# A change to a kernel

A Trainium2 kernel in raw Bass. Each change is traced through the code before it is run; then its result is given, and at the end why.

## The inputs

From the reference program:

~~~python
kernel_name = 'mk_decoder_postln_d1_seqx_r4_8301c0'
~~~

The reference program's inputs, by name, type and shape:

~~~text
x: float32 [2, 1024, 256]
ctx_1024: float32 [2, 77, 256]
mask_SxS2_bf1: bool [1024, 77]
L0_attn_w_qkv: float32 [256, 768]
L0_attn_w_proj: float32 [256, 256]
L0_xattn_Wq: float32 [256, 256]
L0_xattn_bq: float32 [256]
L0_xattn_Wk: float32 [256, 256]
L0_xattn_bk: float32 [256]
L0_xattn_Wv: float32 [256, 256]
L0_xattn_bv: float32 [256]
L0_xattn_Wo: float32 [256, 256]
L0_xattn_bo: float32 [256]
L0_ffn_w1_w: float32 [1024, 256]
L0_ffn_w1_s: float32 [1024]
L0_ffn_w2_w: float32 [1024, 256]
L0_ffn_w2_s: float32 [1024]
L0_ffn_h1_w: float32 [1024, 1024]
L0_ffn_h1_s: float32 [1024]
L0_ffn_h2_w: float32 [1024, 1024]
L0_ffn_h2_s: float32 [1024]
L0_ffn_w3_w: float32 [256, 1024]
L0_ffn_w3_s: float32 [256]
~~~

## The kernel

This version passes the check below. Parts that the changes do not touch are left out, as marked.

~~~python
from contextlib import ExitStack
import numpy as np
import concourse.bass as bass
from concourse import mybir
F32 = mybir.dt.float32
F32R = mybir.dt.float32r
BF16 = mybir.dt.bfloat16
U8 = mybir.dt.uint8
U16 = mybir.dt.uint16
I32 = mybir.dt.int32
ALU = mybir.AluOpType
ACT = mybir.ActivationFunctionType
AXX = mybir.AxisListType.X
P = 128
BATCH, T, D, H, HID, CTX = 2, 1024, 256, 16, 1024, 77
DH = D // H
NT = T // P
KD = D // P
KH = HID // P
NP = H // 2
NG = H // 4
SLOT = 64
MROW = 3 * DH
VW = DH + 1
VROW = H * VW + 16
CP = CTX + 1
CHUNK = 512
NC = T // CHUNK
SCALE = DH ** -0.5
EPS = 1e-5
NEG = -3.0e38
V_LAG = (NT, 5)
CTX_SLOT = (5, 1)
QKBUF = 5
PIECES = 22
# ... lines 36 to 38 left out
CHECK_PARTS = ((0, 7), (7, 14), (14, PIECES))
SCRATCH_PARTS = ((0, 5), (5, 10), (10, 14), (14, 18), (18, PIECES))
UNITS = [(hh, qt, half) for qt in range(NT) for half in range(1 + qt // 4) for hh in (1, 0)]
NU = len(UNITS)
STEPS = [(g, c, kb) for g in range(NG) for c in range(NC) for kb in range(4 * c + 4)]
LAST = len(STEPS)
NS = LAST // NG
CHUNKS = [(g, c) for g, c, kb in STEPS if kb == 0]
CHUNK_END = [1 + max(s for s in range(LAST) if STEPS[s][:2] == gc) for gc in CHUNKS]
def on_diagonal(s):
# ... lines 49 to 86 stand in the diff
            {(0, t): t - NT // 2 for t in range(NT // 2, NT)} | {(1, t): XG * t + X_NORM for t in range(NT)}
    lags = {"yt": (0, 0), "proj": (1, 1), "xt": (3, 3), "q": (4, None)}
    return [(what, k, t) for what, lag in lags.items() for k, t in first if lag[k] is not None and first[k, t] + lag[k] == s]
PER = dict(
# ... lines 91 to 97 stand in the diff
    ln_rstd=2 * NT, ln_done=2 * NT, xt_mm=2 * NT, xt_evac=2 * NT, q_mm=NT, q_add=NT, bo_add=NT, x_lo=NT,
    q_hi=NT, q_lo=NT, xunit_mm=XN, xmax_red=XN, xsub=XN, xturn_mm=XN, xexp_done=XN, xav_done=XN, xy_evac=NT, xy_mm=NT, xy_norm=2 * NT,
# ... lines 100 to 105 left out
Y_BANK, R_BANK = 6, 7
QK_BANKS = ((2, 3), (0, 1))
# ... lines 108 to 114 stand in the diff
F_BANKS = (2, 3, 4, 5)
NORM_BANKS = {"yt": 0, "xt": 0, "proj": 1, "q": 1}
def norm_before(what, k, t):
    uses = [u for name, steps in (("S", S_END), ("X", X_END)) for s in range(steps) for which in (("yt", "proj"), ("xt", "q"))
# ... lines 119 to 122 left out
          for layer, m in [(w, m) for m in range(KH) for w in ("w1", "w2")] + [("h1", m) for m in range(KH)]
          + [("h2", m) for m in range(KH)] + [("w3", i) for i in range(4)]]
# ... lines 125 to 131 stand in the diff
    (0, 0, ("w1", "w2"), ("X", 0, FFN_STEP), ("X", 0, X_END - 1)),
    (0, 0, ("h1",), ("Q", 1, 0), ("Q", 1, 5)),
# ... lines 134 to 139 left out
    (1, 0, ("w1", "w2"), ("X", 1, FFN_STEP), ("X", 1, X_END - 1)),
    (1, 0, ("h1",), ("F", 1, 0), ("F", 1, 7)),
    (1, 0, ("h2",), ("F", 1, 8), ("F", 1, 15)),
    (1, 0, ("w3",), ("F", 1, 16), ("F", 1, 19)),
    (1, 1, ("w1", "w2"), ("F", 1, 20), ("F", 1, 35)),
    (1, 1, ("h1",), ("F", 1, 36), ("F", 1, 43)),
    (1, 1, ("h2",), ("F", 1, 44), ("F", 1, 51)),
    (1, 1, ("w3",), ("F", 1, 52), ("F", 1, 55)),
# ... lines 148 to 163 left out
for _q, _c, _layers, _a, _b in PLAN:
    _a, _b = SLOT_AT[_a], SLOT_AT[_b]
    _work = products_in_order([(n, (layer, m)) for n, (c, layer, m) in enumerate(GROUPS) if c == _c and layer in _layers])
    for _j, (n, i) in enumerate(_work):
        _k = max(_a + _j * (_b - _a + 1) // len(_work), F_DONE.get((_q, n - len(F_BANKS)), -1) + 1)
        F_MM[_k].append((_q, n, i))
        F_START.setdefault((_q, n), _k)
        F_DONE[_q, n] = _k
# ... lines 172 to 175 left out
def ring_uses(n):
    c, layer, m = GROUPS[n]
    pieces = {"w1": [m // 2], "w2": [m // 2], "h1": [PIECE_H[0] + m], "h2": [PIECE_H[1] + m],
              "w3": [PIECE_W3, PIECE_W3 + 1]}[layer]
    return [PIECES * c + i for i in pieces]
# ... lines 181 to 187 stand in the diff
def decoder_layer(nc, a):
    with ExitStack() as ctx:
# ... lines 190 to 211 left out
        low_sums = sb("low_sums", [P, PIECES], F32)
# ... lines 213 to 234 left out
        O_V, O_QK, O_STAGE, O_T = 0, 9216, 25600, 33792
# ... lines 236 to 238 left out
        qk_tok = both("qk_tok", [P, 2, NP, NT, 2 * DH], F32, O_QK)
        x_tok = both("x_tok", [P, NT, D], F32, O_T + 3 * 8192)
        stage = [[at(q, f"stage_{n}", [P, NT * 2, 4, DH], F32R, O_STAGE + 4096 * i) for i, n in enumerate("qk")] for q in range(BATCH)]
# ... lines 242 to 272 left out
        bank_pair = [ctx.enter_context(nc.psum_tensor(f"bank_pair{i}", [P, 2, CHUNK], F32)) for i in range(4)]
        bank = [bank_pair[i // 2][:, i % 2] for i in range(8)]
# ... lines 275 to 282 left out
        S = {n: sem(n) for n in PER}
        for n in "warm_mm check_act check_op flag_mm flag_set".split():
            S[n] = sem(n)
        L = dict(
            a=a, act_raw=act_raw, bank=bank, bank_pair=bank_pair, xprob=xprob, bias_v=bias_v, bias_o=bias_o, bk_t=bk_t, blocks=blocks, bq_t=bq_t, causal_bf=causal_bf,
# ... lines 288 to 290 left out
            minus_half=minus_half, ones=ones, out_done=out_done, prob=prob, qk_tok=qk_tok, xdiff=xdiff, xmax=xmax, xq_f=xq_f, xq_hl=xq_hl, recip=recip,
            resid=resid, resid_f=resid_f, ring=ring, ring_moved=ring_moved, ring_in=ring_in, rope_a=rope_a, rope_b=rope_b, rope_in=rope_in, rstd=rstd,
            scale_w3=scale_w3, scales=scales, scratch_in=scratch_in, set_dve=set_dve, set_pool=set_pool, silu_sb=silu_sb,
            sin_t=sin_t, stage=stage, stats=stats, tok=tok, turned=turned, v_sb=v_sb, var_eps=var_eps, vx=vx, w_in=w_in,
# ... lines 295 to 298 left out
def build_layer(block, L, S):
    a = L["a"]
    bank, ident, tok, turned, stage, prob = (L[k] for k in ("bank", "ident", "tok", "turned", "stage", "prob"))
    x_t, qk_tok, x_tok, v_sb, y_sb, vx = (L[k] for k in ("x_t", "qk_tok", "x_tok", "v_sb", "y_sb", "vx"))
# ... lines 303 to 311 left out
    A_BANK, Y, R = [bank[i] for i in A_BANKS], bank[Y_BANK], bank[R_BANK]
    S_BANK = [bank[i] for i in S_BANKS]
    def wait(eng, q, name, n):
        eng.wait_ge(S[name], PER[name] * q + n)
    def first_sequence_done(eng):
        wait(eng, 0, "x_lo", NT)
    def round_bank(n):
        return Y if n < EARLY and n % 2 else R
# ... lines 320 to 327 stand in the diff
    def score_bank(s, j):
        n = 4 * s + j
        if n >= LATE_SCORE:
            return bank[LATE_S_BANKS[(n - LATE_SCORE) % 4]]
# ... lines 332 to 334 left out
    def norm_bank(what):
        return bank[NORM_BANKS[what]][:, 0:D]
# ... lines 337 to 344 stand in the diff
        return bank[F_BANKS[n % len(F_BANKS)]]
    def ring_tile(r):
# ... lines 347 to 354 left out
    def _(sp):
        def load_tokens(q, i):
            sl = slice(CHUNK * i, CHUNK * (i + 1))
            sp.dma_start(x_t[q][:, :, sl], a["x_t"][q].rearrange("(k p) t -> p k t", p=P)[:, :, sl]).then_inc(S[f"x_t_in{i}"], 16)
        def load_w_qkv(i, sl):
            sp.dma_start(L["w_qkv"][:, :, sl], a["w_qkv"].rearrange("(k p) n -> p k n", p=P)[:, :, sl]).then_inc(L["w_qkv_in"][i], 16)
        def load_context(q):
            sp.dma_start(ctx_t[q][:], a["ctx_t"][q].rearrange("(k p) t -> p k t", p=P)).then_inc(S["ctx_in"], 16)
            for i, n in enumerate(("w_k", "w_v")):
                sp.dma_start(w_kv[q][:, i], a[n].rearrange("(k p) n -> p k n", p=P)).then_inc(S["ctx_in"], 16)
# ... lines 365 to 372 stand in the diff
                    row = SLOT * hh + MROW + r
# ... lines 374 to 380 stand in the diff
                    sp.dma_start(x_tok[q][:], a["x"][q].rearrange("(t p) n -> p t n", p=P)).then_inc(S["x_in"], 16)
                move_rows(q, p)
        def fill_ring(r):
            if r >= RING:
                wait(sp, 0, "f_mm", RING_LAST[r - RING] + 1)
            if RING_MOVED[r]:
                wait(sp, 1, "v_mm", NT)
            sp.dma_start(ring_tile(r)[:], a["scratch"][r % PIECES]).then_inc(ring_in[r % RING], 16)
        def fill_home(n):
            if n == 0:
                wait(sp, 0, "f_mm", len(GROUPS))
            sp.dma_start(home[n][:], a["scratch"][n]).then_inc(home_in, 16)
        def store(q, t):
            wait(sp, q, "o_done", t + 1)
            sp.dma_start(a["out"][q].rearrange("(t p) n -> p t n", p=P)[:, t, :], tok[q][:, t, :]).then_inc(out_done, 16)
        load_tokens(0, 0)
        load_w_qkv(0, slice(0, 2 * D))
        sp.dma_start(L["cos_t"][:], a["cos"]).then_inc(L["rope_in"], 16)
        sp.dma_start(L["sin_t"][:], a["sin"]).then_inc(L["rope_in"], 16)
        load_tokens(0, 1)
        load_w_qkv(1, slice(2 * D, 3 * D))
        sp.dma_start(L["xmask_u8"][:], a["mask"].rearrange("(t p) k -> p t k", p=P)).then_inc(L["mask_in"], 16)
        load_context(0)
        for dst, name in ((L["bias_o"], "bo"), (L["scale_w3"], "s3")):
            sp.dma_start(dst[:], a[name].rearrange("(o n) -> o n", o=1).to_broadcast([P, D])).then_inc(w_in, 16)
        for name in ("w_proj", "w_q", "w_o"):
            sp.dma_start(L[name][:], a[name].rearrange("(k p) n -> p k n", p=P)).then_inc(w_in, 16)
        for dst, name in ((scales, "scales"), (L["bq_t"], "bq_t"), (L["bk_t"], "bk_t"), (L["blocks"], "blocks")):
# ... lines 409 to 418 stand in the diff
        load_tokens(1, 0)
        load_tokens(1, 1)
# ... lines 421 to 423 left out
        for k, (stage_name, q, s) in enumerate(SLOTS):
            for r in RING_FILL[k]:
                fill_ring(r)
            if stage_name == "S":
                attention(1, s)
                if 4 <= s < 4 + PIECES:
# ... lines 430 to 437 left out
        sp.wait_ge(out_done, 16 * NT * BATCH)
    @block.tensor
    def _(pe):
        mm = pe.matmul
        def project_qk(q, t):
# ... lines 443 to 446 left out
            for k in range(KD):
                i = mm(bank[QK_BANKS[q][t % 2]][:], x_t[q][:, k, P * t:P * (t + 1)], L["w_qkv"][:, k, 0:2 * D], start=k == 0, stop=k == KD - 1)
            i.then_inc(S["qk_mm"], 1)
        def project_v(q, t):
# ... lines 451 to 454 left out
            elif V_BANKS[q] == CTX_BANKS[q]:
                wait(pe, q, "ctx_add", 2)
            for k in range(KD):
                i = mm(bank[V_BANKS[q][t % 2]][:, 0:D], x_t[q][:, k, P * t:P * (t + 1)], L["w_qkv"][:, k, 2 * D:3 * D], start=k == 0, stop=k == KD - 1)
            i.then_inc(S["v_mm"], 1)
        def project_ctx(q):
            wait(pe, q, "ctx_in", 64)
            k_bank, v_bank = (bank[i] for i in CTX_BANKS[q])
            for half in range(KD):
                for k in range(KD):
                    m = mm(k_bank[:, P * half:P * half + CTX], w_kv[q][:, 0, k, P * half:P * (half + 1)], ctx_t[q][:, k], start=k == 0, stop=k == KD - 1)
            m.then_inc(S["ctx_mm"], 1)
            for k in range(KD):
# ... lines 468 to 483 stand in the diff
                t = 4 * (i // 2) + j
# ... lines 485 to 495 stand in the diff
            hh, qt, half = UNITS[u]
            k0, k1 = CHUNK * half, min(CHUNK * (half + 1), P * (qt + 1))
            out, r = unit_bank(q, n), slice(SLOT * hh, SLOT * (hh + 1))
            mm(out[:, 0:k1 - k0], qkt(q, p, 0)[r, P * qt:P * (qt + 1)], qkt(q, p, 1)[r, k0:k1], start=True, stop=True).then_inc(S["max_mm"], 1)
        def rows(q, p):
            wait(pe, q, "max_op", 3 * (p + 1))
            out = use_round(q, ("rows", p, 0))
            src = max_split[:, p % 2].rearrange("p h r t -> p (h r t)").bitcast(F32)
            pe.transpose(out[0:32, 0:P], src, ident[:]).then_inc(S["round_mm"], 1)
        def y_turn(q, n):
# ... lines 506 to 509 left out
            m.then_inc(S["round_mm"], 1)
        def score(q, s, j):
# ... lines 512 to 517 left out
            if n == LATE_SCORE:
                wait(pe, q, "max_red", NU * NP)
            if n > LATE_SCORE:
# ... lines 521 to 523 left out
            elif j == 0 and q == 0:
                wait(pe, q, "max_red", 2 * NU)
# ... lines 526 to 530 left out
        def values(q, s):
# ... lines 532 to 534 left out
            if on_diagonal(s):
                wait(pe, q, "select_done", 4 * sum(on_diagonal(i) for i in range(s + 1)))
            n = CHUNKS.index((g, c))
            if s == 0:
                pe.wait_ge(*consumer(q, EARLY - 1))
                pe.wait_ge(*consumer(q, EARLY - 2))
# ... lines 541 to 554 left out
        def y_to_features(q, k, t):
# ... lines 556 to 558 left out
            elif t in (0, NT // 2):
                wait(pe, q, "y_norm", 16 if t else 14)
            if n == 0:
                wait(pe, q, "max_red", NU * NP)
# ... lines 563 to 598 left out
        def x_unit(q, n):
            t, first = n // XG, 2 * (n % XG)
            if n == 0:
# ... lines 602 to 604 left out
                wait(pe, q, "max_red", NU * NP)
# ... lines 606 to 613 left out
            for part, (of_q, of_k) in enumerate(((0, 0), (0, 1), (1, 0))):
                for i in range(2):
                    half, r = (first + i) // 2, slice(SLOT * i, SLOT * (i + 1))
# ... lines 617 to 627 left out
        def x_values(q, n):
            t, first = n // XG, 2 * (n % XG)
            wait(pe, q, "xexp_done", n + 1)
            if n == 0:
                wait(pe, q, "y_evac", 2 * NG)
# ... lines 633 to 639 left out
        def x_y_turn(q, t):
# ... lines 641 to 643 left out
            else:
                wait(pe, q, "y_norm", 4 * NG)
# ... lines 646 to 666 left out
        def f_product(q, n, i, exact):
# ... lines 668 to 679 left out
            if q == 1 and n == i == 0:
                pe.wait_ge(home_in, 16 * PIECES)
# ... lines 682 to 687 left out
            else:
                src = hid[q][int(layer == "h2")]
# ... lines 690 to 693 left out
                if layer == "w3":
                    o = mm(out[:, 0:D], view(src[part][:, k, P * m:P * (m + 1)]), view(tile_w3(f_weights(q, n, k // 4)[:], k), True),
                           start=i == 0, stop=i == last)
                else:
                    o = mm(out[:], view(tile_h(f_weights(q, n, 0)[:], k), True), view(src[part][:, k]), start=i == 0, stop=i == last)
            if i == last:
                o.then_inc(S["f_mm"], 1)
        def f_products(slot, exact, part=0, parts=1):
            if slot is None:
# ... lines 703 to 706 left out
        def projections(q, t, slot=None, exact=True):
            if t < NT:
                project_qk(q, t)
            f_products(slot, exact)
            if t == CTX_SLOT[q]:
                project_ctx(q)
# ... lines 713 to 732 stand in the diff
                if j % 2:
                    f_products(slot, exact, j // 2, 2)
            norm_products(q, "S", s, ("yt", "proj"))
            if 0 <= s - 1 < LAST:
                values(q, s - 1)
            norm_products(q, "S", s, ("xt", "q"))
        def cross_attention(q, s, slot=None, exact=True):
            if s < XN:
                x_unit(q, s)
            norm_products(q, "X", s, ("yt", "proj"))
# ... lines 743 to 749 left out
            norm_products(q, "X", s, ("xt", "q"))
        def from_the_branch(exact):
            for k, (stage_name, q, s) in enumerate(SLOTS):
                if stage_name == "Q":
                    if s == 0:
                        first_sequence_done(pe)
                    projections(q, s, k, exact)
                if stage_name == "S":
                    attention(q, s, k, exact)
                if stage_name == "X":
                    cross_attention(q, s, k, exact)
                if stage_name == "F":
# ... lines 762 to 764 left out
            m = pe.transpose(R[:, P * (i % 4):P * (i % 4 + 1)], ident[:], ident[:])
        m.then_inc(S["warm_mm"], 1)
# ... lines 767 to 774 stand in the diff
        mm(bank[FLAG_BANK][0:1, 0:1], low_max[:], L["ones"][:], start=True, stop=True).then_inc(S["flag_mm"], 1)
# ... lines 776 to 784 left out
                from_the_branch(exact=False)
# ... lines 786 to 793 stand in the diff
                if n == i:
# ... lines 795 to 798 left out
        def v_evac(q, t):
# ... lines 800 to 802 left out
            act.activation(v_sb[q][:, t, 0:H * VW].rearrange("p (h w) -> p h w", w=VW)[:, :, 0:DH],
                           bank[V_BANKS[q][t % 2]][:, 0:D].rearrange("p (h e) -> p h e", e=DH), ACT.Copy).then_inc(S["v_evac"], 1)
        def turn_evac(q, p, i):
# ... lines 806 to 808 left out
            evac_round(q, ("turn", p, i), qkt(q, p, i % 2)[:, c:c + CHUNK], "turn_evac")
        def rows_evac(q, p):
            if p >= 2:
                wait(act, q, f"rows_in{p % 2}", 64 * (p // 2))
            evac_round(q, ("rows", p, 0), max_rows[:, p % 2], "rows_evac", 32, P)
        def exps(q, s, heads):
# ... lines 815 to 818 left out
            for j in heads:
                wait(act, q, "score_mm", 4 * s + j + 1)
# ... lines 821 to 827 stand in the diff
            n = NT * k + t
# ... lines 829 to 831 left out
            else:
                wait(act, q, "score_mm", 4 * NS * (NG - 1))
# ... lines 834 to 858 left out
        def x_y_evac(q, t):
            wait(act, q, "xav_done", XG * (t + 1))
# ... lines 861 to 867 stand in the diff
                c, layer, m = GROUPS[n]
# ... lines 869 to 879 left out
        def projections(q, t):
# ... lines 881 to 894 stand in the diff
            for n in range(2 * NG):
                if CHUNK_END[n] == s and not BY_VECTOR[n]:
                    y_evac(q, n)
            for n in range(PIECES):
                if q == 0 and check_step(n) == s:
                    check_piece(n)
            norm_evacs(q, s)
        def cross_attention(q, s):
            for what, k, t in norm_stages("X", s):
# ... lines 904 to 909 left out
            for what, k, t in norm_stages("X", s):
# ... lines 911 to 913 left out
                    q_hi(q, t)
# ... lines 915 to 921 stand in the diff
            cross_attention(0, s)
        for k in range(END_SLOT):
            f_work(k)
            stage_name, q, s = SLOTS[k] if k < len(SLOTS) else ("F", 1, 0)
            if stage_name == "Q":
                projections(q, s)
            if stage_name == "S":
                attention(q, s)
            if stage_name == "X":
                cross_attention(q, s)
    @block.vector
    def _(dve):
        tt = dve.tensor_tensor
        def rope(q, t):
            wait(dve, q, "qk_mm", t + 1)
            if t >= 2:
                wait(dve, q, "rope_add", t - 1)
            x = bank[QK_BANKS[q][t % 2]][:].rearrange("p (h e) -> p h e", e=DH)
            ra, rb = (r[q][t % 2][:].rearrange("p (h e) -> p h e", e=DH) for r in (L["rope_a"], L["rope_b"]))
            cos, sin = (L[n][:, t].unsqueeze(1).to_broadcast([P, 2 * H, DH]) for n in ("cos_t", "sin_t"))
            h = DH // 2
            tt(ra, x, cos, ALU.mult).then_inc(S["rope_mul"], 1)
            tt(rb[:, :, 0:h], x[:, :, h:DH], sin[:, :, 0:h], ALU.mult).then_inc(S["rope_mul"], 1)
            tt(rb[:, :, h:DH], x[:, :, 0:h], sin[:, :, h:DH], ALU.mult).then_inc(S["rope_mul"], 1)
        def ctx_add(q):
            wait(dve, q, "ctx_in", 64)
            wait(dve, q, "ctx_mm", 1)
            k_bank, v_bank = (bank[i] for i in CTX_BANKS[q])
            tt(kx_f[q][:], k_bank[:, 0:KD * P].rearrange("p (a n) -> p a n", a=KD)[:, :, 0:CTX],
               L["bk_t"][:].unsqueeze(2).to_broadcast([P, KD, CTX]), ALU.add).then_inc(S["ctx_add"], 1)
            wait(dve, q, "ctx_mm", 2)
            tt(vx[0:CTX, 0:H * VW].rearrange("p (h w) -> p h w", w=VW)[:, :, 0:DH],
               v_bank[0:CTX, 0:D].rearrange("p (h e) -> p h e", e=DH),
               L["bias_v"][q][0:CTX].rearrange("p (h e) -> p h e", e=DH), ALU.add).then_inc(S["ctx_add"], 1)
            wait(dve, q, "ctx_add", 1)
# ... lines 957 to 978 stand in the diff
            wait(dve, q, "max_mm", n + 1)
            left = P * (qt + 1) - CHUNK * half
            out = unit_bank(q, n)
            dst = max_raw[:, p % 2, hh, half, qt:qt + 1]
            if left > CHUNK:
                dve.tensor_reduce(dst, out[:], AXX, ALU.max).then_inc(S["max_red"], 1)
            else:
                dve.tensor_tensor_reduce(out=out[:, 0:left], in0=out[:, 0:left], in1=L["causal_bf"][:, CHUNK - left:CHUNK],
# ... lines 987 to 1001 stand in the diff
            if n:
                wait(dve, q, "y_norm", 2 * n)
            dve.reciprocal(rc, y[:, :, :, DH:DH + 1]).then_inc(S["y_norm"], 1)
            wait(dve, q, "y_norm", 2 * n + 1)
            out = tok[q][:, 4 * c:4 * c + 4, 4 * DH * g:4 * DH * (g + 1)].rearrange("p i (j e) -> p i j e", e=DH)
            tt(out, y[:, :, :, 0:DH], rc.to_broadcast([P, 4, 4, DH]), ALU.mult).then_inc(S["y_norm"], 1)
        def x_y_norm(q, t):
            wait(dve, q, "xy_mm", t + 1)
            y = R[:].rearrange("p (h e) -> p h e", h=H)
            rc = recip[:].unsqueeze(2)
            if t:
                wait(dve, q, "xy_norm", 2 * t)
            else:
                wait(dve, q, "y_norm", 4 * NG)
            dve.reciprocal(rc, y[:, :, DH:DH + 1]).then_inc(S["xy_norm"], 1)
            wait(dve, q, "xy_norm", 2 * t + 1)
            tt(tok[q][:, t].rearrange("p (h e) -> p h e", e=DH), y[:, :, 0:DH], rc.to_broadcast([P, H, DH]), ALU.mult).then_inc(S["xy_norm"], 1)
# ... lines 1019 to 1023 left out
        def ln_finish(q, n, xr):
            dve.wait_ge(S["ln_rstd"], n + 1)
            dve.wait_ge(S["ln_aggr"], n + 1)
            dve.tensor_scalar(tok[q][:, n % NT], xr, mean_var[0][:, n % 2, 0:1], rstd[0][:, n % 2], ALU.subtract, ALU.mult).then_inc(S["ln_done"], 1)
        def residual(q, k, t):
# ... lines 1029 to 1039 left out
            else:
                tt(resid[q][t % 2][:], norm_bank("proj"), x_tok[q][:, t], ALU.add).then_inc(S["ln_add"], 1)
            ln_stats(n, resid[q][t % 2][:])
        def q_add(q, t):
            wait(dve, q, "q_mm", t + 1)
            tt(xq_f[q][:, :, P * t:P * (t + 1)], norm_bank("q").rearrange("p (a n) -> p a n", a=KD),
               L["bq_t"][:].unsqueeze(2).to_broadcast([P, KD, P]), ALU.add).then_inc(S["q_add"], 1)
        def x_softmax(q, n):
            src = x_units[:, :, 0:4 * CP].rearrange("p i (j k) -> p i j k", k=CP)[:, :, :, 0:CTX]
            wait(dve, q, "xunit_mm", n + 1)
            dve.tensor_reduce(xmax[:, n % 2], src, AXX, ALU.max).then_inc(S["xmax_red"], 1)
# ... lines 1051 to 1053 left out
            tt(xdiff[q][n % 3][:, :, :, 0:CTX], src, xmax[:, n % 2].unsqueeze(3).to_broadcast([P, 2, 4, CTX]), ALU.subtract).then_inc(S["xsub"], 1)
        def input_lo(q, t):
            wait(dve, q, "xt_evac", NT + t + 1)
            sl = slice(P * t, P * (t + 1))
            tt(x_hl[q][1][:, :, sl], norm_bank("xt").rearrange("p (k n) -> p k n", k=KD),
               x_hl[q][0][:, :, sl].bitcast(F32), ALU.subtract).then_inc(S["x_lo"], 1)
        def norm_work(q, stage_name, s, which=("proj", "rest")):
# ... lines 1061 to 1074 left out
        def out_stats(q, t, src):
# ... lines 1076 to 1078 left out
            tt(xr[:], src, L["scale_w3"][:], ALU.mult).then_inc(S["o_mul"], 1)
            dve.wait_ge(S["o_mul"], n + 1)
            tt(xr[:], xr[:], tok[q][:, t], ALU.add).then_inc(S["o_add"], 1)
# ... lines 1082 to 1085 left out
        def out_finish(q, t):
# ... lines 1087 to 1089 left out
            dve.tensor_scalar(tok[q][:, t], resid_f[q][t % 2][:], mean_var[1][:, t % 2, 0:1], rstd[1][:, t % 2], ALU.subtract, ALU.mult).then_inc(S["o_done"], 1)
# ... lines 1091 to 1118 left out
        def mask_bias():
            dve.wait_ge(L["mask_in"], 16)
            dve.wait_ge(set_dve, 1)
            dve.tensor_scalar(L["xmask_bias"][:, :, 0:CTX], L["xmask_u8"][:], 1.0, -NEG, ALU.subtract, ALU.mult).then_inc(set_dve, 1)
# ... lines 1123 to 1126 left out
        def projections(q, t):
            if t < NT:
                rope(q, t)
            if t == CTX_SLOT[q] + 1:
# ... lines 1131 to 1144 stand in the diff
                    y_norm(q, n)
                if CHUNK_END[n] == s and BY_VECTOR[n]:
                    y_evac(q, n)
            if q == 0 and s == MASK_STEP:
                mask_bias()
            if q == 0 and s == LAST:
                dve.wait_ge(S["check_act"], PIECES)
                dve.tensor_reduce(low_max[:], low_sums[:], AXX, ALU.max).then_inc(S["check_op"], 1)
                dve.wait_ge(S["check_op"], 1)
                dve.tensor_scalar(low_max[:], low_max[:], 1.0, None, ALU.min).then_inc(S["check_op"], 1)
            norm_work(q, "S", s, ("proj",))
            norm_finish(q, "S", s)
            norm_work(q, "S", s, ("rest",))
        def cross_attention(q, s):
            if s < XN:
                x_softmax(q, s)
            norm_finish(q, "X", s)
            norm_work(q, "X", s, ("proj",))
            if s >= XY and (s - XY) % XG == 0 and (s - XY) // XG < NT:
                x_y_norm(q, (s - XY) // XG)
            norm_work(q, "X", s, ("rest",))
# ... lines 1166 to 1174 stand in the diff
        for s in range(FFN_STEP):
            cross_attention(0, s)
        for k in range(END_SLOT):
            f_work(k)
            stage_name, q, s = SLOTS[k] if k < len(SLOTS) else ("F", 1, 0)
            if stage_name == "Q":
                projections(q, s)
            if stage_name == "S":
                attention(q, s)
            if stage_name == "X":
                cross_attention(q, s)
    @block.gpsimd
    def _(pool):
        pt = pool.tensor_tensor
        def fill(q):
            pool.memset(v_sb[q][:], 1.0).then_inc(S["filled"], 1)
            pool.memset(stage[q][0][:, :, 3].bitcast(F32), 0.0).then_inc(S["filled"], 1)
            pool.memset(stage[q][1][:, :, 3].bitcast(F32), -1.0).then_inc(S["filled"], 1)
        def rope_add(q, t):
            wait(pool, q, "rope_mul", 3 * (t + 1))
# ... lines 1195 to 1205 stand in the diff
            for j in range(4):
                wait(pool, q, "exp_done", 4 * s + j + 1)
                pr = prob[q][4 * (s % 2) + j][:, 0:P]
                pool.affine_select(out=pr, in_=pr, compare_op=ALU.is_ge, fill=0.0, base=0,
                                   pattern=[[1, P]], channel_multiplier=-1).then_inc(S["select_done"], 1)
        def split_max(q, p):
# ... lines 1212 to 1218 stand in the diff
        def ln_rstd(n):
            pool.wait_ge(S["ln_aggr"], n + 1)
# ... lines 1221 to 1224 left out
            pt(rstd[0][:, n % 2], var_eps[0][:, n % 2], L["minus_half"][:], ALU.pow).then_inc(S["ln_rstd"], 1)
        def out_rstd(n):
# ... lines 1227 to 1231 left out
            pt(rstd[1][:, n % 2], var_eps[1][:, n % 2], L["minus_half"][:], ALU.pow).then_inc(S["o_rstd"], 1)
        def f_work(slot):
            for q, n in F_AFTER[slot]:
# ... lines 1235 to 1237 left out
                elif layer != "w1":
                    r = 24 * c + 8 * LAYER_NUMBER[layer] + m
                    dst = hid[q][int(layer == "h1")]
                    wait(pool, q, "f_hi", r + 1)
                    pt(dst[1][:, m], act_raw[q][r % 3][:], dst[0][:, m].bitcast(F32), ALU.subtract).then_inc(S["f_lo"], 1)
        def context_blocks(q):
            wait(pool, q, "ctx_split", 2)
            pool.wait_ge(w_in, 16 * 9)
            for part in range(2):
                for half in range(KD):
                    pt(kx_blocks[part][:, half, :, 0:CTX], kx_hl[q][part][:, half].bitcast(F32).unsqueeze(1).to_broadcast([P, 4, CTX]),
                       L["blocks"][:].unsqueeze(2).to_broadcast([P, 4, CTX]), ALU.mult).then_inc(S["ctx_blocks"], 1)
        def projections(q, t):
            if t < NT:
                rope_add(q, t)
# ... lines 1253 to 1265 stand in the diff
            for what, k, t in norm_stages(stage_name, s):
                if what == "q":
                    wait(pool, q, "q_hi", t + 1)
                    sl = slice(P * t, P * (t + 1))
                    pt(xq_hl[q][1][:, :, sl], xq_f[q][:, :, sl], xq_hl[q][0][:, :, sl].bitcast(F32), ALU.subtract).then_inc(S["q_lo"], 1)
                if what == "proj":
                    ln_rstd(2 * NT * q + NT * k + t)
            for what, k, t in norm_stages(stage_name, s - 1):
                if what == "proj" and k == 0:
                    wait(pool, q, "ln_done", t + 1)
                    pt(x_tok[q][:, t], tok[q][:, t], L["bias_o"][:], ALU.add).then_inc(S["bo_add"], 1)
        def cross_attention(q, s):
            norm_work(q, "X", s)
# ... lines 1279 to 1289 left out
                               pattern=[[-1, P]], channel_multiplier=1).then_inc(set_pool, 1)
        last = L["causal_bf"][:, CHUNK - P:CHUNK]
# ... lines 1292 to 1300 stand in the diff
        for s in range(FFN_STEP):
            cross_attention(0, s)
        for k in range(END_SLOT):
            f_work(k)
            stage_name, q, s = SLOTS[k] if k < len(SLOTS) else ("F", 1, 0)
            if stage_name == "Q":
                projections(q, s)
            if stage_name == "S":
                attention(q, s)
            if stage_name == "X":
                cross_attention(q, s)
def rope_tables():
    half = DH // 2
    theta = (np.float32(1.0) / np.float32(10000.0) ** (np.arange(half, dtype=np.float32) / np.float32(half))).astype(np.float32)
# ... lines 1315 to 1317 left out
    sin[:, :half] *= -1
    return [np.ascontiguousarray(t.reshape(NT, P, DH).transpose(1, 0, 2)) for t in (cos, sin)]
# ... lines 1320 to 1324 left out
def kernel(**inputs):
# ... lines 1326 to 1330 left out
    arrays = {
# ... lines 1332 to 1337 left out
        "scales": np.stack([g[f"L0_ffn_{n}_s"].reshape(KH, P).T for n in ("w1", "w2", "h1", "h2")], axis=1),
        "blocks": (np.arange(P)[:, None] // DH % 4 == np.arange(4)).astype(np.float32),
# ... lines 1340 to 1352 left out
~~~

## The check

Each version is built for the chip and then run in the instruction-level simulator with its race detector on. The run must end, and the outputs must be finite and agree with the reference within bounds. A version can fail by a data race, a semaphore race, a deadlock, NaN or inf, wrong values, a read of memory that it has not written, or a refusal by the build. The simulator fills memory that was never written with NaN and refuses most reads of bytes that still belong to an earlier tile. The race detector takes semaphore waits and drains, with what follows from them, as order. Queue order serves between TensorE's matmuls and transposes, except in the row-tile case below; on another engine it does not order a compute instruction's write after an earlier compute instruction's read, whatever the distance. It also counts as data races, when nothing orders them, two engines on one PSUM bank and 32-partition quadrant, reads included; two matmuls from different row tiles of one tiling mode into one bank and quadrant; and two Pool instructions in which different Q7 cores both read or both write the same 16 partitions, the cores being counted from each operand's start partition. A wait on an engine's compute instruction covers its earlier compute instructions. Most reads of SBUF or PSUM bytes last written under another tensor's name are refused, padding included.

## Change 1, to the kernel above

~~~diff
--- before.py
+++ after.py
@@ -49,38 +49,51 @@
     return STEPS[s][2] >= 4 * STEPS[s][1]
 def pair_base(p):
     return NS * (p // 2) - (7 if p % 2 == 0 else 1)
-def stage_step(p):
-    return pair_base(p) - 13
-def turn_step(p, i):
+FIRST_STEP = (-11, pair_base(0) - 13)
+Q_STEP = FIRST_STEP[0] - (NT + V_LAG[0])
+STAGES = [[(Q_STEP + 4, 0, 0), (Q_STEP + 7, 1, 0), (Q_STEP + 9, 0, 1), (Q_STEP + 14, 1, 1)] +
+          [(pair_base(p) - 13, p, None) for p in range(2, NP)], [(pair_base(p) - 13, p, None) for p in range(NP)]]
+def stage_done(q, p, half):
+    return 2 * (1 + max(n for n, (s, pair, h) in enumerate(STAGES[q]) if pair == p and h in (half, None)))
+def turn_step(q, p, i):
+    if q == 0 and p < 2:
+        return ((Q_STEP + 6, Q_STEP + 6, Q_STEP + 12, Q_STEP + 13), (Q_STEP + 9, Q_STEP + 9, -11, -10))[p][i]
     return pair_base(p) - 12 + i
-def max_step(p, u):
+def max_step(q, p, u):
+    if q == 0 and p < 2:
+        return Q_STEP + 7 + 3 * p + u // 4 if u < 8 else -11 + 4 * p + (u - 8) // 4
     return pair_base(p) - 8 + u // 4
-def rows_step(p):
-    return pair_base(p) - 2
+def rows_step(q, p):
+    return max_step(q, p, NU - 1) + 1
 def y_step(n):
     return CHUNK_END[n] + 1
-FIRST_STEP = stage_step(0)
 FINAL_STEP = y_step(2 * NG - 1)
+UNIT_AT = [{pu: n for n, pu in enumerate(sorted(((p, u) for p in range(NP) for u in range(NU)), key=lambda pu: (max_step(q, *pu), pu)))}
+           for q in range(BATCH)]
 def check_step(n):
-    return FIRST_STEP + 4 + n * (-FIRST_STEP - 4) // PIECES
+    return FIRST_STEP[0] + n // 2
 MASK_STEP = LAST - NS // 2
 NORM_STEP = y_step(2 * NG - 2) + 1
 S_END = FINAL_STEP + 1
-ROUNDS = []
-for _s in range(FIRST_STEP, FINAL_STEP + 1):
-    ROUNDS += [("turn", p, i) for p in range(NP) for i in range(4) if turn_step(p, i) == _s]
-    ROUNDS += [("rows", p, 0) for p in range(NP) if rows_step(p) == _s]
-    ROUNDS += [("y", n, 0) for n in range(2 * NG) if y_step(n) == _s]
-    if _s == 0:
-        EARLY = len(ROUNDS)
-ROUND_AT = {r: n for n, r in enumerate(ROUNDS)}
+ROUNDS = [[], []]
+for _q in range(BATCH):
+    for _s in range(Q_STEP, FINAL_STEP + 1):
+        ROUNDS[_q] += [("turn", p, i) for p in range(NP) for i in range(4) if turn_step(_q, p, i) == _s]
+        ROUNDS[_q] += [("rows", p, 0) for p in range(NP) if rows_step(_q, p) == _s]
+        ROUNDS[_q] += [("y", n, 0) for n in range(2 * NG) if y_step(n) == _s]
+        if _s == 0:
+            EARLY = len(ROUNDS[_q])
+ROUND_AT = [{r: n for n, r in enumerate(rounds)} for rounds in ROUNDS]
+assert ROUNDS[0][EARLY:] == ROUNDS[1][EARLY:]
+def turns_done(q, p, i):
+    return sum(r[0] == "turn" for r in ROUNDS[q][:ROUND_AT[q]["turn", p, i] + 1])
 XG = NG // 2
 XN = NT * XG
 XTURN, XVALUES, XY = 1, 2, 2 * XG
 X_NORM = XY + 1
 FFN_STEP = XN + 1
 X_END = XG * (NT - 1) + X_NORM + 4
-LATE_SCORE = 4 * (1 + max(max_step(p, u) for p in range(NP) for u in range(NU)))
+LATE_SCORE = 4 * (1 + max(max_step(0, p, u) for p in range(NP) for u in range(NU)))
 BY_VECTOR = [4 * end > LATE_SCORE for end in CHUNK_END]
 def norm_stages(stage, s):
     first = {(0, t): NORM_STEP + t for t in range(NT // 2)} if stage == "S" else \
@@ -91,7 +104,7 @@
     x_t_in0=16, x_t_in1=16, ctx_in=64, x_in=16, rows_in0=64 * NG, rows_in1=64 * NG,
     filled=3, qk_mm=NT, v_mm=NT, rope_mul=3 * NT, rope_add=NT, v_evac=NT,
     ctx_mm=2, ctx_add=2, ctx_split=2, ctx_blocks=4,
-    stage_hi=2 * NP, stage_lo=2 * NP, round_mm=len(ROUNDS), turn_evac=4 * NP, rows_evac=NP, y_norm=4 * NG,
+    stage_hi=2 * len(STAGES[0]), stage_lo=2 * len(STAGES[0]), round_mm=len(ROUNDS[0]), turn_evac=4 * NP, rows_evac=NP, y_norm=4 * NG,
     max_mm=NU * NP, max_red=NU * NP, max_op=3 * NP, score_mm=4 * LAST, exp_done=4 * LAST,
     select_done=4 * sum(on_diagonal(s) for s in range(LAST)), av_done=LAST, y_evac=2 * NG,
     yt_mm=2 * NT, yt_evac=2 * NT, proj_mm=2 * NT, ln_add=2 * NT, ln_stats=2 * NT, ln_aggr=2 * NT, ln_eps=2 * NT,
@@ -108,7 +121,8 @@
 V_BANKS = ((4, 5), (6, 7))
 CTX_BANKS = ((0, 1), (6, 7))
 FLAG_BANK = 5
-FIRST_UNITS = (2 * NU, sum(max_step(p, u) < 0 for p in range(NP) for u in range(NU)))
+Q_UNITS = 16
+FIRST_UNITS = (2 * NU, sum(max_step(1, p, u) < 0 for p in range(NP) for u in range(NU)))
 SHARED = (6, 2)
 assert LATE_SCORE % len(S_BANKS) == 0
 XUNIT_PAIR, XTURN_PAIR = 1, 2
@@ -125,7 +139,7 @@
 PER_CHUNK = len(GROUPS) // NC
 ALONE = 56
 SLOTS = [("X", 0, s) for s in range(FFN_STEP, X_END)] + [("Q", 1, t) for t in range(NT + V_LAG[1])] + \
-        [("S", 1, s) for s in range(FIRST_STEP, S_END)] + [("X", 1, s) for s in range(X_END)] + [("F", 1, j) for j in range(ALONE)]
+        [("S", 1, s) for s in range(FIRST_STEP[1], S_END)] + [("X", 1, s) for s in range(X_END)] + [("F", 1, j) for j in range(ALONE)]
 SLOT_AT = {slot: n for n, slot in enumerate(SLOTS)}
 END_SLOT = len(SLOTS) + 4
 PLAN = [
@@ -181,7 +195,7 @@
 RING_LAST = [max(n for n in range(len(GROUPS)) if r in ring_uses(n)) for r in range(NC * PIECES)]
 RING_SLOT = [0 if r < RING else F_DONE[0, RING_LAST[r - RING]] + 1 for r in range(NC * PIECES)]
 RING_FILL = [[r for r in range(RING, NC * PIECES) if RING_SLOT[r] == k] for k in range(END_SLOT)]
-MOVED = SLOT_AT["S", 1, FIRST_STEP]
+MOVED = SLOT_AT["S", 1, FIRST_STEP[1]]
 RING_MOVED = [r % RING >= 2 and RING_SLOT[r] >= MOVED for r in range(NC * PIECES)]
 RING_LEFT = max(RING_LAST[r] for r in range(NC * PIECES) if r % RING >= 2 and not RING_MOVED[r])
 assert all(RING_SLOT[r] <= F_START[0, n] for n in range(len(GROUPS)) for r in ring_uses(n))
@@ -320,8 +334,12 @@
     def qkt(q, p, which):
         return turned[q][p % QKBUF][which]
     def unit_bank(q, n):
+        if q == 0 and n < Q_UNITS:
+            return bank[n % 2]
         return bank[n % SHARED[q]] if n < FIRST_UNITS[q] else A_BANK[n % len(A_BANKS)]
     def units_ahead(q, n):
+        if q == 0 and n < Q_UNITS + SHARED[0]:
+            return 2 if n < Q_UNITS else 4
         if n < FIRST_UNITS[q]:
             return SHARED[q]
         return 2 if q and n < FIRST_UNITS[q] + 2 else len(A_BANKS)
@@ -337,8 +355,8 @@
     def v_window(v, h):
         return v[:, VW * h:VW * h + 32]
     def consumer(q, n):
-        kind = ROUNDS[n][0]
-        count = sum(r[0] == kind for r in ROUNDS[:n + 1])
+        kind = ROUNDS[q][n][0]
+        count = sum(r[0] == kind for r in ROUNDS[q][:n + 1])
         name = {"turn": "turn_evac", "rows": "rows_evac", "y": "y_norm"}[kind]
         return S[name], PER[name] * q + count * (2 if kind == "y" else 1)
     def f_bank(n):
@@ -365,8 +383,8 @@
             sp.dma_start(L["bias_v"][q][:], a["bv"].rearrange("(o n) -> o n", o=1).to_broadcast([P, D])).then_inc(S["ctx_in"], 16)
         def move_rows(q, p):
             wait(sp, q, "rows_evac", p + 1)
-            wait(sp, q, "turn_evac", 4 * p + 4)
-            wait(sp, q, "max_mm", NU * (p + 1))
+            wait(sp, q, "turn_evac", turns_done(q, p, 3))
+            wait(sp, q, "max_mm", UNIT_AT[q][p, NU - 1] + 1)
             for hh in range(2):
                 for r in range(2):
                     q0 = 16 * hh + 8 * r
@@ -374,7 +392,7 @@
                     sp.dma_start(qkt(q, p, 0)[row:row + 1, :].bitcast(F32), max_rows[q0:q0 + 8, p % 2, :].bitcast(F32)).then_inc(S[f"rows_in{p % 2}"], 16)
         def attention(q, s):
             for p in range(NP):
-                if rows_step(p) != s:
+                if rows_step(q, p) != s:
                     continue
                 if p == 6:
                     wait(sp, q, "score_mm", 4 * NS * 2)
@@ -409,10 +427,10 @@
             sp.dma_start(dst[:], a[name]).then_inc(w_in, 16)
         for part, (i, j) in enumerate(CHECK_PARTS):
             sp.dma_start(checked[:, i:j], a["w_ffn"][i:j].rearrange("i p n -> p i n")).then_inc(L["check_in"][part], 16)
-        for s in range(FIRST_STEP, S_END):
+        for s in range(FIRST_STEP[0], S_END):
             attention(0, s)
             for n, (i, j) in enumerate(SCRATCH_PARTS):
-                if s == rows_step(2 + n):
+                if s == rows_step(0, 2 + n):
                     sp.dma_start(a["scratch"][i:j], a["w_ffn"][i:j]).then_inc(L["scratch_in"], 16)
         sp.wait_ge(S["check_act"], PIECES)
         sp.wait_ge(L["scratch_in"], 16 * len(SCRATCH_PARTS))
@@ -468,16 +486,16 @@
                 m = mm(v_bank[0:CTX, 0:D], ctx_t[q][:, k], w_kv[q][:, 1, k], start=k == 0, stop=k == KD - 1)
             m.then_inc(S["ctx_mm"], 1)
         def use_round(q, key):
-            n = ROUND_AT[key]
+            n = ROUND_AT[q][key]
             if n >= 1 and n >= EARLY:
                 pe.wait_ge(*consumer(q, n - 1))
             if 2 <= n <= EARLY:
                 pe.wait_ge(*consumer(q, n - 2))
             return round_bank(n)
         def turn(q, p, i):
-            if i == 0:
-                wait(pe, q, "stage_hi", 2 * (p + 1))
-                wait(pe, q, "stage_lo", 2 * (p + 1))
+            if i % 2 == 0:
+                wait(pe, q, "stage_hi", stage_done(q, p, i // 2))
+                wait(pe, q, "stage_lo", stage_done(q, p, i // 2))
             out = use_round(q, ("turn", p, i))
             st = stage[q][i % 2][:].bitcast(F32)
             for j in range(4):
@@ -485,11 +503,13 @@
                 m = pe.transpose(out[:, P * j:P * (j + 1)], st[:, 2 * t:2 * t + 2].rearrange("p h a e -> p (h a e)"), ident[:])
             m.then_inc(S["round_mm"], 1)
         def max_unit(q, p, u):
-            n = NU * p + u
+            n = UNIT_AT[q][p, u]
+            if n == 0:
+                wait(pe, q, "ctx_add", 2)
             if u == 0:
-                wait(pe, q, "turn_evac", 4 * p + 2)
+                wait(pe, q, "turn_evac", turns_done(q, p, 1))
             if UNITS[u][1] == 4 and UNITS[u - 1][1] == 3:
-                wait(pe, q, "turn_evac", 4 * (p + 1))
+                wait(pe, q, "turn_evac", turns_done(q, p, 3))
             ahead = units_ahead(q, n)
             if n >= ahead:
                 wait(pe, q, "max_red", n - ahead + 1)
@@ -713,20 +733,20 @@
             if t >= V_LAG[q]:
                 project_v(q, t - V_LAG[q])
         def attention(q, s, slot=None, exact=True):
-            if s == FIRST_STEP:
+            if s == FIRST_STEP[q]:
                 wait(pe, q, "v_evac", NT)
                 wait(pe, q, "rope_mul", 3 * NT)
                 wait(pe, q, "ctx_add", 2)
-            units = [(p, u) for p in range(NP) for u in range(NU) if max_step(p, u) == s]
+            units = [(p, u) for p in range(NP) for u in range(NU) if max_step(q, p, u) == s]
             for j in range(4):
                 if 0 <= s < LAST:
                     score(q, s, j)
                 for unit in units[j:j + 1]:
                     max_unit(q, *unit)
-                for kind, i, k in ROUNDS:
-                    if kind == "turn" and j == 1 and turn_step(i, k) == s:
+                for kind, i, k in ROUNDS[q]:
+                    if kind == "turn" and j == 1 and turn_step(q, i, k) == s:
                         turn(q, i, k)
-                    if kind == "rows" and j == 1 and rows_step(i) == s:
+                    if kind == "rows" and j == 1 and rows_step(q, i) == s:
                         rows(q, i)
                     if kind == "y" and j == 3 and y_step(i) == s:
                         y_turn(q, i)
@@ -767,8 +787,9 @@
         pe.wait_ge(L["w_qkv_in"][0], 16)
         for t in range(NT + V_LAG[0]):
             projections(0, t)
+            attention(0, Q_STEP + t)
         pe.wait_ge(w_in, 16 * 9)
-        for s in range(FIRST_STEP, S_END):
+        for s in range(FIRST_STEP[0], S_END):
             attention(0, s)
         pe.wait_ge(S["check_op"], 2)
         wait(pe, 0, "exp_done", 4 * LAST)
@@ -786,8 +807,8 @@
     @block.scalar
     def _(act):
         def evac_round(q, key, out, name, rows=P, columns=CHUNK):
-            wait(act, q, "round_mm", ROUND_AT[key] + 1)
-            src = round_bank(ROUND_AT[key])[0:rows, 0:columns]
+            wait(act, q, "round_mm", ROUND_AT[q][key] + 1)
+            src = round_bank(ROUND_AT[q][key])[0:rows, 0:columns]
             act.activation(out, src, ACT.Copy).then_inc(S[name], 1)
         def check_piece(n):
             for part, (i, j) in enumerate(CHECK_PARTS):
@@ -821,7 +842,7 @@
                 act.activation(prob[q][4 * (s % 2) + j][:, 0:n], score_bank(s, j)[:, 0:n], ACT.Exp, scale=SCALE).then_inc(S["exp_done"], 1)
         def y_evac(q, n):
             if n:
-                wait(act, q, "round_mm", ROUND_AT[("y", n - 1, 0)] + 1)
+                wait(act, q, "round_mm", ROUND_AT[q][("y", n - 1, 0)] + 1)
             wait(act, q, "av_done", CHUNK_END[n])
             act.activation(y_sb[q][:], Y[:], ACT.Copy).then_inc(S["y_evac"], 1)
         def yt_evac(q, k, t):
@@ -861,7 +882,7 @@
             if t:
                 wait(act, q, "xy_mm", t)
             else:
-                wait(act, q, "round_mm", len(ROUNDS))
+                wait(act, q, "round_mm", len(ROUNDS[q]))
             act.activation(y_sb[q][:], Y[:], ACT.Copy).then_inc(S["xy_evac"], 1)
         def f_work(slot):
             for q, n in F_AFTER[slot]:
@@ -881,14 +902,14 @@
             if 0 <= t - V_LAG[q] < NT:
                 v_evac(q, t - V_LAG[q])
         def attention(q, s):
-            if s == FIRST_STEP:
+            if s == FIRST_STEP[q]:
                 wait(act, q, "rope_add", NT)
             if 0 <= s < LAST:
                 exps(q, s, (0, 1))
-            for kind, i, j in ROUNDS:
-                if kind == "turn" and turn_step(i, j) == s:
+            for kind, i, j in ROUNDS[q]:
+                if kind == "turn" and turn_step(q, i, j) == s:
                     turn_evac(q, i, j)
-                if kind == "rows" and rows_step(i) == s:
+                if kind == "rows" and rows_step(q, i) == s:
                     rows_evac(q, i)
             if 0 <= s < LAST:
                 exps(q, s, (2, 3))
@@ -915,7 +936,8 @@
         act.wait_ge(set_pool, 11)
         for t in range(NT + V_LAG[0]):
             projections(0, t)
-        for s in range(FIRST_STEP, S_END):
+            attention(0, Q_STEP + t)
+        for s in range(FIRST_STEP[0], S_END):
             attention(0, s)
         act.wait_ge(S["check_act"], PIECES)
         for s in range(FFN_STEP):
@@ -957,22 +979,24 @@
             dve.tensor_copy(kx_hl[q][0][:], kx_f[q][:]).then_inc(S["ctx_split"], 1)
             wait(dve, q, "ctx_split", 1)
             tt(kx_hl[q][1][:], kx_f[q][:], kx_hl[q][0][:].bitcast(F32), ALU.subtract).then_inc(S["ctx_split"], 1)
-        def stage_hi(q, p):
+        def stage_hi(q, n):
+            step, p, half = STAGES[q][n]
+            t0, t1 = (0, NT) if half is None else (NT // 2 * half, NT // 2 * (half + 1))
             if p == 0:
-                wait(dve, q, "rope_add", NT)
+                wait(dve, q, "rope_add", t1)
                 wait(dve, q, "filled", 3)
             else:
-                wait(dve, q, "round_mm", ROUND_AT[("turn", p - 1, 3)] + 1)
+                wait(dve, q, "round_mm", ROUND_AT[q][("turn", p - 1, 3 if half is None else 2 * half + 1)] + 1)
             for i in range(2):
-                src = qk_tok[q][:, i, p].rearrange("p t (h e) -> p (t h) e", h=2).unsqueeze(2).to_broadcast([P, 2 * NT, 2, DH])
-                dst = stage[q][i][:, :, 0:3 if i else 2:2 if i else 1]
+                src = qk_tok[q][:, i, p, t0:t1].rearrange("p t (h e) -> p (t h) e", h=2).unsqueeze(2).to_broadcast([P, 2 * (t1 - t0), 2, DH])
+                dst = stage[q][i][:, 2 * t0:2 * t1, 0:3 if i else 2:2 if i else 1]
                 dve.tensor_copy(dst, src).then_inc(S["stage_hi"], 1)
-            for i in range(2) if p == 0 else ():
-                wait(dve, q, "stage_hi", i + 1)
-                src = qk_tok[q][:, i, p].rearrange("p t (h e) -> p (t h) e", h=2)
-                tt(stage[q][i][:, :, 1 if i else 2], src, stage[q][i][:, :, 0].bitcast(F32), ALU.subtract).then_inc(S["stage_lo"], 1)
+            for i in range(2) if n == 0 else ():
+                wait(dve, q, "stage_hi", 2 * n + i + 1)
+                src = qk_tok[q][:, i, p, t0:t1].rearrange("p t (h e) -> p (t h) e", h=2)
+                tt(stage[q][i][:, 2 * t0:2 * t1, 1 if i else 2], src, stage[q][i][:, 2 * t0:2 * t1, 0].bitcast(F32), ALU.subtract).then_inc(S["stage_lo"], 1)
         def reduce_unit(q, p, u):
-            n = NU * p + u
+            n = UNIT_AT[q][p, u]
             hh, qt, half = UNITS[u]
             if u == 0 and p >= 2:
                 wait(dve, q, "max_op", 3 * (p - 1))
@@ -987,15 +1011,15 @@
                                          scale=1.0, scalar=NEG, op0=ALU.add, op1=ALU.max, accum_out=dst).then_inc(S["max_red"], 1)
         def join_max(q, p):
             raw_max = max_raw[:, p % 2]
-            wait(dve, q, "max_red", NU * (p + 1))
+            wait(dve, q, "max_red", UNIT_AT[q][p, NU - 1] + 1)
             tt(raw_max[:, :, 0, 4:NT], raw_max[:, :, 0, 4:NT], raw_max[:, :, 1, 4:NT], ALU.max).then_inc(S["max_op"], 1)
         def y_evac(q, n):
-            wait(dve, q, "round_mm", ROUND_AT[("y", n - 1, 0)] + 1)
+            wait(dve, q, "round_mm", ROUND_AT[q][("y", n - 1, 0)] + 1)
             wait(dve, q, "y_evac", n)
             wait(dve, q, "av_done", CHUNK_END[n])
             dve.tensor_copy(y_sb[q][:], Y[:]).then_inc(S["y_evac"], 1)
         def y_norm(q, n):
-            wait(dve, q, "round_mm", ROUND_AT[("y", n, 0)] + 1)
+            wait(dve, q, "round_mm", ROUND_AT[q][("y", n, 0)] + 1)
             g, c = CHUNKS[n]
             y = R[:].rearrange("p (i j e) -> p i j e", i=4, j=4)
             rc = recip[:].rearrange("p (i j o) -> p i j o", i=4, j=4)
@@ -1131,14 +1155,14 @@
                 dve.wait_ge(w_in, 16 * 9)
                 ctx_add(q)
         def attention(q, s):
-            for p in range(NP):
-                if stage_step(p) == s:
-                    stage_hi(q, p)
+            for n, (step, p, half) in enumerate(STAGES[q]):
+                if step == s:
+                    stage_hi(q, n)
             for p in range(NP):
                 for u in range(NU):
-                    if max_step(p, u) == s:
+                    if max_step(q, p, u) == s:
                         reduce_unit(q, p, u)
-                if max_step(p, NU - 1) == s:
+                if max_step(q, p, NU - 1) == s:
                     join_max(q, p)
             for n in range(2 * NG):
                 if y_step(n) == s:
@@ -1166,9 +1190,11 @@
         dve.memset(L["xmask_bias"][:], 0.0).then_inc(set_dve, 1)
         dve.wait_ge(L["rope_in"], 16 * 2)
         dve.wait_ge(set_pool, 11)
-        for t in range(NT):
-            projections(0, t)
-        for s in range(FIRST_STEP, S_END):
+        for t in range(NT + V_LAG[0]):
+            if t < NT:
+                projections(0, t)
+            attention(0, Q_STEP + t)
+        for s in range(FIRST_STEP[0], S_END):
             attention(0, s)
         dve.wait_ge(S["flag_mm"], 1)
         dve.tensor_copy(low_any[:], bank[FLAG_BANK][0:1, 0:1]).then_inc(S["flag_set"], 1)
@@ -1195,11 +1221,13 @@
             out = qk_tok[q][:, :, :, t].rearrange("p a b e -> p (a b) e")
             ra, rb = (r[q][t % 2][:].rearrange("p (a e) -> p a e", a=2 * NP) for r in (L["rope_a"], L["rope_b"]))
             pt(out, ra, rb, ALU.add).then_inc(S["rope_add"], 1)
-        def stage_lo(q, p):
+        def stage_lo(q, n):
+            step, p, half = STAGES[q][n]
+            t0, t1 = (0, NT) if half is None else (NT // 2 * half, NT // 2 * (half + 1))
             for i in range(2):
-                wait(pool, q, "stage_hi", 2 * p + i + 1)
-                src = qk_tok[q][:, i, p].rearrange("p t (h e) -> p (t h) e", h=2)
-                pt(stage[q][i][:, :, 1 if i else 2], src, stage[q][i][:, :, 0].bitcast(F32), ALU.subtract).then_inc(S["stage_lo"], 1)
+                wait(pool, q, "stage_hi", 2 * n + i + 1)
+                src = qk_tok[q][:, i, p, t0:t1].rearrange("p t (h e) -> p (t h) e", h=2)
+                pt(stage[q][i][:, 2 * t0:2 * t1, 1 if i else 2], src, stage[q][i][:, 2 * t0:2 * t1, 0].bitcast(F32), ALU.subtract).then_inc(S["stage_lo"], 1)
         def select(q, s):
             if not on_diagonal(s):
                 return
@@ -1212,7 +1240,7 @@
             raw_max, sp = max_raw[:, p % 2], max_split[:, p % 2]
             wait(pool, q, "max_op", 3 * p + 1)
             if p >= 2:
-                wait(pool, q, "round_mm", ROUND_AT[("rows", p - 2, 0)] + 1)
+                wait(pool, q, "round_mm", ROUND_AT[q][("rows", p - 2, 0)] + 1)
             pool.tensor_copy(sp[:, :, 0], raw_max[:, :, 0]).then_inc(S["max_op"], 1)
             wait(pool, q, "max_op", 3 * p + 2)
             pt(sp[:, :, 1], raw_max[:, :, 0], sp[:, :, 0].bitcast(F32), ALU.subtract).then_inc(S["max_op"], 1)
@@ -1253,13 +1281,13 @@
             if t == NT:
                 context_blocks(q)
         def attention(q, s):
-            for p in range(1, NP):
-                if stage_step(p) == s:
-                    stage_lo(q, p)
+            for n, (step, p, half) in enumerate(STAGES[q]):
+                if step == s and n:
+                    stage_lo(q, n)
             if 0 <= s < LAST:
                 select(q, s)
             for p in range(NP):
-                if max_step(p, NU - 1) == s:
+                if max_step(q, p, NU - 1) == s:
                     split_max(q, p)
             norm_work(q, "S", s)
         def norm_work(q, stage_name, s):
@@ -1292,9 +1320,11 @@
         pool.affine_select(out=last, in_=last, compare_op=ALU.is_ge, fill=NEG, base=0,
                            pattern=[[-1, P]], channel_multiplier=1).then_inc(set_pool, 1)
         fill(0)
-        for t in range(NT + 1):
-            projections(0, t)
-        for s in range(FIRST_STEP, S_END):
+        for t in range(NT + V_LAG[0]):
+            if t <= NT:
+                projections(0, t)
+            attention(0, Q_STEP + t)
+        for s in range(FIRST_STEP[0], S_END):
             attention(0, s)
         pool.wait_ge(S["check_act"], PIECES)
         fill(1)
~~~

### Trace

1. Hunks in order.
   - Step tables: `FIRST_STEP=(-11,-20)`, `Q_STEP=-27`, `STAGES`, per-sequence turn/max/rows steps, `UNIT_AT`, `ROUNDS[q]`, `check_step`.
   - `PER`: `stage_hi`, `stage_lo`, `round_mm` sizes. `Q_UNITS=16`, `FIRST_UNITS`, `SLOTS`, `MOVED`.
   - `unit_bank`/`units_ahead`: banks 0,1 for the first 16 units of sequence 0.
   - `consumer`, `move_rows`, SP loop start, scratch steps.
   - PE: `use_round`, `turn` and `max_unit` waits, attention interleaved with projections.
   - ACT: evacuations by `ROUND_AT[q]`, interleaving.
   - DVE: half staging, `reduce_unit`, `join_max`, interleaving.
   - Pool: `stage_lo` by n, `split_max`, interleaving.

2. Constants. NU=24, NS=12, LAST=48; `pair_base` is -7, -1, 5, 11 and so on. For q=0, t=0..15 runs steps -27..-12. Stages: (-23,p0,half 0), (-20,p1,0), (-18,p0,1), (-13,p1,1), then -8 for p2 and onward: 10 entries. q=1 has 8. `PER["stage_hi"]=20`, and sequence 0 makes 2x10 increments, so the q=1 base of 20 is exact. For `stage_lo`, DVE makes 2 (n=0) and Pool 18: also 20.

3. Unit schedule, q=0: p0 u0-7 at -20,-19; p1 u0-7 at -17,-16; p0 u8-23 at -11..-8; p1 u8-23 at -7..-4; p2 at -3..2; p3 at 3..8. PE takes only `units[j:j+1]`, four per step. Could a step hold more and drop some? No two pairs share a step, and each has four. UNIT_AT gives 0-7, 8-15, 16-31, 32-47, 48 on. DVE walks p then u at equal steps, the same order, so `max_red` counts match.

4. Rounds, q=0: turns (0,0),(0,1) at -21; (1,0),(1,1) at -18; (0,2) -15; (0,3) -14; (1,2) -11; (1,3) -10; (2,0) and rows 0 at -7; (2,1)..(2,3) -6..-4; rows 1 at -3; (3,0) -1; (3,1) 0. That is 16 = EARLY. For q=1: 4+4+1+4+1+2 = 16 as well. The assertion holds and total lengths agree. PE and ACT walk this list in the same order.

5. PSUM banks in the projection phase. QK uses 2,3; V uses 4,5; context 0,1; rounds 6,7; early units 0,1. Do units meet the context? `project_ctx` is at t=5, DVE `ctx_add` at t=6, the first unit at t=7 with `if n == 0: wait(pe, q, "ctx_add", 2)`, which covers DVE's reads of both banks. Rounds alternate R and Y; n=2 waits for consumer 0, n=3 for consumer 1.

6. Bank handover at n=16. Ahead is 4 for n=16..21. n=16, 17 take banks 4,5, after `v_evac` NT at -11. n=18 takes bank 0, waits `max_red` 15, and its last user was n=14: exact. n=19 takes bank 1, waits 16, last user n=15: exact. n=20, 21 take banks 2,3 after `rope_mul` 24. n=22 returns to bank 4 with ahead 6, waits 17, covering n=16. At n=48 the old A_BANK switch has the same index. Closed.

7. Early stage/turn dependencies. DVE t=4: rope 4, then stage n=0 waits `rope_add` 4 and `filled` 3; Pool's `fill(0)` and rope_add 0..3 come earlier. PE t=6: the turn waits `stage_hi` 2, `stage_lo` 2. DVE t=7: n=1 waits `round_mm` 2, met at PE t=6. PE t=7: units wait `turn_evac` 2, from ACT t=6. n=2 waits `max_red` 1, and DVE reduces at t=7 after stage n=1. Pool t=7 handles n=1 once `stage_hi` is 3. Every wait points backwards in this order: no cycle.

8. Reuse of halves. p1 half 0 writes rows 0:8 after turn (0,1). p0 half 1 writes rows 8:16, which nothing has read. p1 half 1 waits turn (0,3), `round_mm` 6. PE waited there for `stage_lo` 6 (`stage_done(0,0,1)` with n=2 gives 6), so Pool's reads are ordered too. p2 waits turn (1,3), `round_mm` 8, behind `stage_lo` 8. `stage_done` for p1 gives 4 and 8, for p2 10. Closed.

9. `stage_lo` has two incrementers. Could Pool's first increment meet PE's wait for 2? Pool's waits `stage_hi` 3, which DVE issues only after `round_mm` 2, itself behind `stage_lo` 2. No semaphore race.

10. qk_tok: DVE and Pool stage t 0..3 while Pool's `rope_add` writes t=4..7. The destination `[:, :, :, t]` and source `t0:t1` name disjoint 32-element runs. Half 1 waits `rope_add` 8.

11. Max path. `join_max(0)` waits `max_red` 32, p1 waits 48. `max_op` has DVE and Pool increments: can join 1 run before split 0 ends? PE `rows(0)` at -7 waits `max_op` 3, and p1's unit 23 is issued at -4, after it; join 1 needs that unit. Ordered. rows 1 at -3 likewise precedes p2's end at 2. `max_raw[0]` reuse by p2 at -3 waits `max_op` 3.
   - `causal_bf` is read by DVE at t=7; `filled` 3 was waited at stage n=0, and the mask's `affine_select` precedes `fill(0)` on Pool.

12. Row moves. p0: `turn_evac` `turns_done`=6, `max_mm` 32, so the last unit has read the row before the DMA overwrites it. p1: 8 and 48. SP starts at -11, and its first rows step is -7. Scratch copies at p2..p6 remain. Units at qt=4 wait `turns_done(q,p,3)`; smaller qt use only columns 0..511, which turns 0,1 fill.

13. Check pieces: `-11+n//2` gives -11..-1, all 22 covered, after the scalar engine's `rope_add` NT wait. LATE_SCORE uses max step 32 as before. The score wait `max_red` 48 still covers exactly pairs 0 and 1.

14. Aliasing. `turn_evac` now writes `turned[0][0]` at t=6, while rope buffers, `x_t` and context tiles are live, and scalar's `wait rope_add NT` comes only at -11. Do these per-sequence tiles share bytes with turned slots 0 or 1? The printed placements show v_sb, qk_tok, stage and O_T apart, with `x_tok` on slot 3 only. The placements of `rope_a`, `x_t` and `w_kv` are left out. Nothing printed shows an overlap; this stays the open risk.

15. Weighing. Counts, banks, sharing of `stage`, and queue orders all close. The riskiest visible access is unit n=18 on bank 0, closed by `wait(pe, q, "max_red", n - ahead + 1)` = 15. The unseen placements leave some chance of a data race. The forecast is a pass.

Verdict before the run: it passes the check (chance of passing: 77 in 100).

### Result

The version passed the check. It also gave the right result on a Trainium2 chip.

## Why change 1 passed

A near version failed with a semaphore race:

~~~text
SemaphoreRace: DVE (I-12925) increments semaphore 134:stage_lo from 4 to 5 and is not ordered after PE (I-592)'s wait for it >= 4, which can be met by Pool (I-15153) (incremented it to 3), Pool (I-15155) (incremented it to 4) and also by Pool (I-15153) (incremented it to 3) and this update: on hardware the wait may pass after either.
~~~

From that version to this one:

~~~diff
--- before.py
+++ after.py
@@ -992,5 +992,5 @@
                 dst = stage[q][i][:, 2 * t0:2 * t1, 0:3 if i else 2:2 if i else 1]
                 dve.tensor_copy(dst, src).then_inc(S["stage_hi"], 1)
-            for i in range(2) if p == 0 else ():
+            for i in range(2) if n == 0 else ():
                 wait(dve, q, "stage_hi", 2 * n + i + 1)
                 src = qk_tok[q][:, i, p, t0:t1].rearrange("p t (h e) -> p (t h) e", h=2)
@@ -1283,5 +1283,5 @@
         def attention(q, s):
             for n, (step, p, half) in enumerate(STAGES[q]):
-                if step == s and p:
+                if step == s and n:
                     stage_lo(q, n)
             if 0 <= s < LAST:
~~~

The easiest place to break is `stage_lo`, which DVE and Pool both increment. PE's `turn` now waits for intermediate counts: `stage_done` gives 2, 4, 6 and 8 for the four half stages.

In the near version DVE's guard was `if p == 0` and Pool's `step == s and p`, so DVE also did n=2 (pair 0, half 1). That branch of `stage_hi` waits only `rope_add` and `filled`, plus DVE's own `stage_hi`. Nothing orders it after Pool's n=1 increments or PE's wait for 4, likely that of `turn(0, 1, 0)`. The message says so: Pool's 3 plus DVE's update can also meet >= 4, with Pool's second subtraction unfinished.

With `if n == 0` and `step == s and n`, DVE increments only to 2 in sequence 0, and Pool makes all 18 others in its own order. The handover is ordered too. Pool's first increment waits `stage_hi` 3. DVE issues that copy after `round_mm` 2, and the turns behind it come after PE's wait for `stage_lo` 2.

The deciding rule comes from the message: an increment that a wait is not meant to count, but that could help to meet it, must be ordered after that wait or after the increments that the wait counts. The chip run of this version was right; the near version on a chip is not run.

The trace in hindsight. The forecast was right. Step 9 decided it, with step 2's split "DVE makes 2 (n=0) and Pool 18": it asked whether the two incrementers of `stage_lo` could mix, and closed it through `stage_hi` 3 and `round_mm` 2. It did not say that giving n=2 to Pool is what keeps the wait for 4 safe, though its count implies it.

The recount agrees: 16 early rounds in both sequences, `max_red` 15 for n=18, `max_mm` 32 and 48 for the row moves.

Step 14 rested on left-out placements of `turned`, `rope_a`, `x_t` and `w_kv`. The pass settles that the race detector found no unordered overlap there. Step 6's switch at n=48 also leans on `A_BANKS`, which is left out.

To carry over. When a staging job is split into halves and its semaphore has two incrementing engines, list which engine makes each increment and check that every change of engine is ordered after the earlier waits on that semaphore, or after the increments that those waits count.
